# A change to a kernel

A Trainium2 kernel in Tile for eight cores. Each change is traced through the code before it is run; then its result is given, and at the end why.

## The inputs

From the reference program:

~~~python
kernel_name = 'mk_macaron_d1_jaxref_r8_a60bdd'
~~~

The reference program's inputs, by name, type and shape, before any split over the cores:

~~~text
L0_attn_x: bfloat16 [1, 2048, 128]
L0_attn_wq: bfloat16 [128, 128]
L0_attn_w_down: bfloat16 [128, 64]
L0_attn_wk_up: bfloat16 [64, 128]
L0_attn_wv_up: bfloat16 [64, 128]
L0_attn_wo: bfloat16 [128, 128]
L0_ffn_in_proj_w: bfloat16 [384, 128]
L0_ffn_in_proj_b: bfloat16 [384]
L0_ffn_out_proj_w: bfloat16 [128, 128]
L0_ffn_out_proj_b: bfloat16 [128]
L0_ffn_ln1_g: bfloat16 [128]
L0_ffn_ln1_b: bfloat16 [128]
L0_ffn_ln2_g: bfloat16 [128]
L0_ffn_ln2_b: bfloat16 [128]
L0_ffn_wg: bfloat16 [128, 8]
L0_ffn_w1: bfloat16 [8, 128, 512]
L0_ffn_b1: bfloat16 [8, 512]
L0_ffn_w2: bfloat16 [8, 512, 128]
L0_ffn_b2: bfloat16 [8, 128]
~~~

## The kernel

This version passes the check below.

~~~python
import numpy as np
import ml_dtypes
import concourse.bass as bass
from concourse import mybir
from contextlib import ExitStack
BF = mybir.dt.bfloat16
F32 = mybir.dt.float32
U32 = mybir.dt.uint32
ALU = mybir.AluOpType
AF = mybir.ActivationFunctionType
ALL = [list(range(8))]
CORES = ("core_a", "core_b", "hbm")
SCALE = float(1.0 / np.sqrt(np.float32(8.0)))
def input_shard_spec():
    return {
        "L0_ffn_w1": (CORES, None, None),
        "L0_ffn_w2": (CORES, None, None),
        "L0_ffn_b1": (CORES, None),
        "L0_ffn_b2": (CORES, None),
    }
def _shared_table():
    p = np.arange(128)
    ident = np.eye(128)
    center = np.eye(128) - 1.0 / 128
    both = []
    for j in (p % 4, p // 2 % 4):
        both.append(((j[:, None] == j[None]) & (p[:, None] < p[None])).astype(float))
        both.append((j[:, None] == np.arange(4)[None]).astype(float))
    perm = np.zeros((128, 128))
    perm[p, p // 8 * 8 + p % 4 * 2 + p // 4 % 2] = 1
    head = (p[:, None] // 8 % 8 == np.arange(8)[None]).astype(float)
    iota = np.tile(np.arange(8.0), (128, 1))
    return np.concatenate([ident, center, both[0], both[2], perm, both[1], both[3], head, iota], 1).astype(np.float32)
def _core_table():
    p = np.arange(128)
    inv = 1.0 / 10000.0 ** (np.arange(0, 8, 2, dtype=np.float32) / 8)
    freq = inv[(p % 8) // 2]
    out = np.zeros((8, 128, 896), np.float32)
    for c in range(8):
        for a in range(2):
            tok = ((4 * a + p % 4) * 256 + 32 * c + p // 4).astype(np.float32)
            ang = (tok[None] * freq[:, None]).astype(np.float32)
            out[c, :, a * 256 : a * 256 + 128] = np.cos(ang)
            out[c, :, a * 256 + 128 : a * 256 + 256] = np.sin(ang)
        out[c, 0, 512:640] = np.where(p // 16 > c, -30000.0, 0.0)
        out[c, 64, 512:640] = out[c, 0, 512:640]
        for f, jj in enumerate((p % 4, p // 2 % 4)):
            for r in range(8):
                for j in range(4):
                    out[c, r * 4 + j, 640 + 128 * f : 768 + 128 * f] = (j < jj) | ((j == jj) & (r < c))
    return out
def kernel(tc, ins, outs):
    nc = tc.nc
    I = {k.replace("L0_ffn_", "").replace("L0_attn_", "a_"): v for k, v in ins.items()}
    out = outs[0]
    bf = ml_dtypes.bfloat16
    shared_d = nc.inline_tensor(_shared_table().astype(bf), name="shared_tab")
    core_d = nc.inline_tensor(_core_table().astype(bf), name="core_tab")
    with ExitStack() as es:
        wp = es.enter_context(tc.sbuf_pool(name="wp", bufs=1))
        sp = es.enter_context(tc.sbuf_pool(name="sp", bufs=2))
        pp = es.enter_context(tc.sbuf_pool(name="pp", bufs=6))
        psS = es.enter_context(tc.psum_pool(name="psS", bufs=3))
        psA = es.enter_context(tc.psum_pool(name="psA", bufs=1))
        psM = es.enter_context(tc.psum_pool(name="psM", bufs=1))
        def W(shape, dt=BF, name=None):
            return wp.tile(shape, dt, name=name)
        def M(dt=F32, wide=True):
            n = 512 if dt == F32 else 1024
            if wide:
                return psS.tile([128, 2 * n], dt, name="S", tag="S")
            return psM.tile([128, n], dt, name="m", tag="m")
        sh = W([128, 664], BF, "sh")
        nc.scalar.dma_start(out=sh[:], in_=shared_d[:, :])
        ident, center, perm = sh[:, 0:128], sh[:, 128:256], sh[:, 512:640]
        before = sh[:, 256:384], sh[:, 384:512]
        page = sh[:, 640:644], sh[:, 644:648]
        head, iota = sh[:, 648:656], sh[:, 656:664]
        wv_s, ow_s = W([128, 128], BF, "wv_s"), W([128, 128], BF, "ow_s")
        nc.scalar.dma_start(out=ow_s[:], in_=I["out_proj_w"][:, :])
        nc.scalar.dma_start(out=wv_s[:], in_=I["in_proj_w"][256:384, :])
        w1_s, w2_s = W([128, 512], BF, "w1_s"), W([128, 4, 128], BF, "w2_s")
        nc.scalar.dma_start(out=w1_s[:], in_=I["w1"][0])
        nc.scalar.dma_start(out=w2_s[:], in_=I["w2"][0].rearrange("(f p) k -> p f k", p=128))
        nc.scalar.preload_act_table_set("natural_log_exp_and_others")
        pid = nc.sync.partition_id()
        xv = I["a_x"][0].rearrange("(a j r i) d -> r a i j d", a=2, r=8, i=32)
        x_in = []
        for a in range(2):
            t = W([128, 128], BF, f"x{a}")
            nc.sync.dma_start(out=t[:], in_=xv[bass.ds(pid, 1), a])
            x_in.append(t)
        ct = W([128, 896], BF, "ct")
        nc.sync.dma_start(out=ct[:], in_=core_d[bass.ds(pid, 1)].rearrange("o p f -> (o p) f"))
        maskK, prior = ct[:, 512:640], (ct[:, 640:768], ct[:, 768:896])
        rowsA, rowsB = W([128, 128], BF, "rowsA"), W([128, 128], BF, "rowsB")
        nc.vector.memset(rowsA[:], 0.0)
        nc.vector.memset(rowsB[:], 0.0)
        nc.gpsimd.dma_start(out=rowsA[0:1, :], in_=I["in_proj_b"][256:384].unsqueeze(0))
        nc.gpsimd.dma_start(out=rowsA[1:2, :], in_=I["out_proj_b"][:].unsqueeze(0))
        nc.gpsimd.dma_start(out=rowsA[2:3, :], in_=I["ln1_g"][:].unsqueeze(0))
        nc.gpsimd.dma_start(out=rowsA[3:4, :], in_=I["ln1_b"][:].unsqueeze(0))
        nc.gpsimd.dma_start(out=rowsB[0:4, :], in_=I["b1"][0].rearrange("(f p) -> f p", p=128))
        nc.gpsimd.dma_start(out=rowsB[4:5, :], in_=I["b2"][:, :])
        nc.gpsimd.dma_start(out=rowsB[5:6, :], in_=I["ln2_g"][:].unsqueeze(0))
        nc.gpsimd.dma_start(out=rowsB[6:7, :], in_=I["ln2_b"][:].unsqueeze(0))
        wg_s = W([128, 8], BF, "wg_s")
        nc.sync.dma_start(out=wg_s[:], in_=I["wg"][:, :])
        wq_s, wd_s = W([128, 128], BF, "wq_s"), W([128, 64], BF, "wd_s")
        wkv_s, wo_s = W([64, 2, 128], BF, "wkv_s"), W([128, 128], BF, "wo_s")
        nc.sync.dma_start(out=wd_s[:], in_=I["a_w_down"][:, :])
        nc.sync.dma_start(out=wkv_s[:, 0, :], in_=I["a_wk_up"][:, :])
        nc.sync.dma_start(out=wkv_s[:, 1, :], in_=I["a_wv_up"][:, :])
        nc.sync.dma_start(out=wq_s[:], in_=I["a_wq"][:, :])
        nc.sync.dma_start(out=wo_s[:], in_=I["a_wo"][:, :])
        eps = W([128, 1], F32, "eps")
        nc.vector.memset(eps[:], 1e-5)
        mhalf = W([128, 1], F32, "mhalf")
        nc.vector.memset(mhalf[:], -0.5)
        ones = W([128, 128], BF, "ones")
        nc.vector.memset(ones[:], 1.0)
        onesH = W([128, 4, 32], BF, "onesH")
        nc.vector.memset(onesH[:], 0.0)
        for hh in range(4):
            nc.vector.memset(onesH[:, hh, 8 * hh : 8 * hh + 8], 1.0)
        ident32 = W([128, 128], F32, "ident32")
        nc.vector.tensor_copy(ident32[:], ident)
        center32 = W([128, 128], F32, "center32")
        nc.vector.tensor_copy(center32[:], center)
        perm32 = W([128, 128], F32, "perm32")
        iota32 = W([128, 8], U32, "iota32")
        nc.vector.tensor_copy(iota32[:], iota)
        W12all = W([128, 8, 128], BF, "W12all")
        b12all = W([128, 8, 128], BF, "b12all")
        Call = [[W([128, 8], BF, f"C{f}{a}") for a in range(2)] for f in range(2)]
        Kall = [W([128, 8, 128], BF, f"K{a}") for a in range(2)]
        Vall = [W([128, 8, 128], BF, f"V{a}") for a in range(2)]
        Fall = [W([64, 8, 2, 128], BF, f"F{a}") for a in range(2)]
        nc.vector.memset(b12all[:], 0.0)
        for f in range(2):
            for a in range(2):
                nc.vector.memset(Call[f][a][:], 0.0)
        shared_outs = [W12all, b12all, *Call[0], *Call[1], *Kall, *Vall, *Fall]
        cc = es.enter_context(
            tc.collective(replica_groups=ALL, shared_outs=[t[:] for t in shared_outs], sems=12)
        )
        sem_of = {id(t): cc.sems[n] for n, t in enumerate(shared_outs)}
        def gather(dst, src, pattern, to=None, **kw):
            s = sem_of[id(dst)]
            inc = 0
            for t, f in zip(to or [dst[:]], src if isinstance(src, list) else [src]):
                inc += cc.remote_dma_broadcast_einops(t, f, remote_sem=s, repeat=pattern, **kw)
            cc.wait_inc(s, inc, acquire=[dst[:]])
        Qf = [W([128, 2, 4, 128], BF, f"Qf{a}") for a in range(2)]
        Vp = [W([128, 8, 4, 4, 32], BF, f"Vp{a}") for a in range(2)]
        nc.vector.memset(Vp[0][:], 0.0)
        nc.gpsimd.memset(Vp[1][:].rearrange("p x g h c -> p (x g h c)").bitcast(F32), 0.0)
        owT_p = M(BF)
        nc.tensor.transpose(owT_p[:, 0:128], ow_s[:], ident)
        owT = W([128, 128], BF, "owT")
        nc.vector.tensor_copy(owT[:], owT_p[:, 0:128])
        wf_p = M()
        nc.tensor.matmul(wf_p[:, 0:128], wv_s[:], owT[:], start=True, stop=True)
        G = W([128, 128], F32, "G")
        nc.vector.tensor_tensor(G[:], wf_p[:, 0:128], ident32[:], op=ALU.add)
        M1_p = M()
        nc.tensor.matmul(M1_p[:, 0:128], center32[:], G[:], start=True, stop=True)
        M1 = W([128, 128], F32, "M1")
        nc.vector.tensor_copy(M1[:], M1_p[:, 0:128])
        rowsA_p = M(BF)
        nc.tensor.transpose(rowsA_p[:, 0:128], rowsA[:], ident)
        cols = W([128, 4], F32, "cols")
        nc.vector.tensor_copy(cols[:], rowsA_p[:, 0:4])
        bvb = W([128, 1], BF, "bvb")
        nc.vector.tensor_copy(bvb[:], rowsA_p[:, 0:1])
        g1c, b1c = cols[:, 2:3], cols[:, 3:4]
        def row(rows, n):
            return ident[:, n : n + 1].to_broadcast([128, 128]), rows[:]
        bias_p = M()
        nc.tensor.matmul(bias_p[:, 0:128], bvb[:].to_broadcast([128, 128]), owT[:], start=True, stop=False)
        nc.tensor.matmul(bias_p[:, 0:128], *row(rowsA, 1), start=False, stop=True)
        biasbc = W([128, 128], F32, "biasbc")
        nc.scalar.copy(biasbc[:], bias_p[:, 0:128])
        wg32 = W([128, 8], F32, "wg32")
        w12, b12 = W([128, 128], BF, "w12"), W([1, 128], BF, "b12")
        rep = W([128, 4, 128], F32, "rep")
        g1b, b1b, g2h, b2h = (rep[:, n, :] for n in range(4))
        wqk = W([128, 4, 128], BF, "wqk")
        wvv = W([128, 128], BF, "wvv")
        def setup():
            w1T_p = M(BF)
            for f in range(4):
                nc.tensor.transpose(w1T_p[:, f * 128 : f * 128 + 128], w1_s[:, f * 128 : f * 128 + 128], ident)
            w1T = W([128, 512], BF, "w1T")
            nc.scalar.copy(w1T[:], w1T_p[:, 0:512])
            yield
            w12_p = M()
            for f in range(4):
                nc.tensor.matmul(w12_p[:, 0:128], w1T[:, f * 128 : f * 128 + 128], w2_s[:, f, :], start=f == 0, stop=f == 3)
            nc.scalar.copy(w12[:], w12_p[:, 0:128])
            gather(W12all, w12[:], "R p f -> S p R f")
            nc.vector.tensor_copy(wg32[:], wg_s[:])
            yield
            colB_p = M(BF)
            nc.tensor.transpose(colB_p[:, 0:128], rowsB[:], ident)
            colsb = W([128, 4], BF, "colsb")
            nc.scalar.copy(colsb[:], colB_p[:, 0:4])
            b12_p = M()
            for f in range(4):
                nc.tensor.matmul(b12_p[0:1, 0:128], colsb[:, f : f + 1], w2_s[:, f, :], start=f == 0, stop=False)
            nc.tensor.matmul(b12_p[0:1, 0:128], ident[:, 4:5], rowsB[:], start=False, stop=True)
            nc.scalar.copy(b12[:], b12_p[0:1, 0:128])
            gather(b12all, b12[:], "R p f -> S p R f", to=[b12all[0:1]])
            yield
            rep_p = M()
            for n, src in enumerate((row(rowsA, 2), row(rowsA, 3), row(rowsB, 5), row(rowsB, 6))):
                nc.tensor.matmul(rep_p[:, n * 128 : n * 128 + 128], *src, start=True, stop=True)
            nc.scalar.copy(rep[:, 0:2, :].rearrange("p a b -> p (a b)"), rep_p[:, 0:256])
            nc.scalar.mul(rep[:, 2:4, :].rearrange("p a b -> p (a b)"), rep_p[:, 256:512], 0.5)
            yield
            wdT_p = M(BF)
            nc.tensor.transpose(wdT_p[0:64, 0:128], wd_s[:], ident)
            wdT = W([64, 128], BF, "wdT")
            nc.scalar.copy(wdT[:], wdT_p[0:64, 0:128])
            wkv_p = M()
            nc.tensor.matmul(wkv_p[:, 0:256], wdT[:], wkv_s[:].rearrange("p a b -> p (a b)"), start=True, stop=True)
            nc.scalar.copy(wvv[:], wkv_p[:, 128:256])
            nc.scalar.copy(wqk[:, 0, :], wkv_p[:, 0:128])
            nc.scalar.copy(wqk[:, 2, :], wq_s[:])
            yield
            for w in (0, 2):
                pair = lambda n: wqk[:, n, :].rearrange("p (m two) -> p m two", two=2)
                nc.scalar.mul(pair(w + 1)[:, :, 0], pair(w)[:, :, 1], -1.0)
                nc.scalar.copy(pair(w + 1)[:, :, 1], pair(w)[:, :, 0])
            yield
        def stats(src, nm, pool):
            s6 = sp.tile([128, 6], F32, name="s6")
            nc.vector.bn_stats(s6[:], src)
            mv = sp.tile([128, 2], F32, name="mv" + nm)
            nc.vector.bn_aggr(mv[:], s6[:])
            r = sp.tile([128, 1], F32, name="r" + nm)
            if pool:
                nc.gpsimd.tensor_tensor(r[:], mv[:, 1:2], eps[:], op=ALU.add)
                nc.gpsimd.tensor_tensor(r[:], r[:], mhalf[:], op=ALU.pow)
            else:
                nc.scalar.activation(r[:], mv[:, 1:2], AF.Ln, bias=eps[:])
                nc.scalar.activation(r[:], r[:], AF.Exp, scale=-0.5)
            return mv[:, 0:1], r[:]
        def ffn(f, a, xin, idn, dst, shadow, pool):
            def m(dt=F32):
                return M(dt, wide=not shadow)
            def copy(o, i):
                if shadow:
                    nc.vector.tensor_copy(o, i)
                else:
                    nc.scalar.copy(o, i)
            xT_p = m(BF if idn is ident else F32)
            nc.tensor.transpose(xT_p[:, 0:128], xin, idn)
            xT = sp.tile([128, 128], F32, name="xT")
            copy(xT[:], xT_p[:, 0:128])
            _, r0 = stats(xin, "0", pool in (1, 3))
            yield
            z = m()
            nc.tensor.matmul(z[:, 0:128], xT[:], M1[:], start=True, stop=True)
            u = sp.tile([128, 128], F32, name="u")
            nc.vector.scalar_tensor_tensor(u[:], z[:, 0:128], r0, biasbc[:], op0=ALU.mult, op1=ALU.add)
            m1, r1 = stats(u[:], "1", pool in (1, 3))
            n1 = sp.tile([128, 128], F32, name="n1")
            nc.vector.tensor_scalar(n1[:], u[:], m1, r1, op0=ALU.subtract, op1=ALU.mult)
            yield
            nT_p = m()
            nc.tensor.transpose(nT_p[:, 0:128], n1[:], ident32[:])
            yT = sp.tile([128, 128], F32, name="yT")
            nc.vector.tensor_scalar(yT[:], nT_p[:, 0:128], g1c, b1c, op0=ALU.mult, op1=ALU.add)
            yTb = sp.tile([128, 128], BF, name="yTb")
            (nc.vector.tensor_copy if pool in (1, 3) else nc.scalar.copy)(yTb[:], yT[:])
            yield
            lg = m()
            nc.tensor.matmul(lg[:, 0:8], yT[:], wg32[:], start=True, stop=True)
            mx = sp.tile([128, 8], F32, name="mx")
            nc.vector.max(mx[:], lg[:, 0:8])
            ix = sp.tile([128, 8], U32, name="ix")
            nc.vector.max_index(ix[:], mx[:], lg[:, 0:8])
            oh = sp.tile([128, 8], BF, name="oh")
            nc.vector.tensor_tensor(oh[:], iota32[:], ix[:, 0:1].to_broadcast([128, 8]), op=ALU.is_equal)
            nmx = sp.tile([128, 1], F32, name="nmx")
            nc.vector.tensor_scalar(nmx[:], mx[:, 0:1], -1.0, None, op0=ALU.mult)
            ex = sp.tile([128, 8], F32, name="ex")
            es_ = sp.tile([128, 1], F32, name="es_")
            nc.scalar.activation(ex[:], lg[:, 0:8], AF.Exp, bias=nmx[:], accum_out=es_[:])
            y1 = sp.tile([128, 128], F32, name="y1")
            nc.gpsimd.tensor_tensor(y1[:], n1[:], g1b, op=ALU.mult)
            nc.gpsimd.tensor_tensor(y1[:], y1[:], b1b, op=ALU.add)
            yield
            cnt = m()
            nc.tensor.matmul(cnt[0:4, 0:8], page[f], oh[:], start=True, stop=True)
            cs = sp.tile([4, 8], BF, name="cs")
            nc.vector.tensor_copy(cs[:], cnt[0:4, 0:8])
            gather(Call[f][a], cs[:], "R p f -> S (R p) f", to=[Call[f][a][0:32]])
            gate = sp.tile([128, 1], F32, name="gate")
            nc.vector.reciprocal(gate[:], es_[:])
            yield
            xb = sp.tile([128, 128], F32, name="xb")
            nc.gpsimd.tensor_tensor(xb[:], xin, b2h, op=ALU.add)
            pm = sp.tile([128, 8, 128], BF, name="pm")
            for h in range(2):
                P = m()
                nc.tensor.matmul(P[:, 0:512], yTb[:], W12all[:, 4 * h : 4 * h + 4, :].rearrange("p e k -> p (e k)"), start=True, stop=False)
                nc.tensor.matmul(P[:, 0:512], ones[:], b12all[:, 4 * h : 4 * h + 4, :].rearrange("p e k -> p (e k)"), start=False, stop=True)
                nc.vector.tensor_tensor(
                    pm[:, 4 * h : 4 * h + 4, :],
                    P[:, 0:512].rearrange("p (e k) -> p e k", e=4),
                    oh[:, 4 * h : 4 * h + 4].unsqueeze(2).to_broadcast([128, 4, 128]),
                    op=ALU.mult,
                )
                yield
            osel_p = m()
            for e in range(8):
                nc.tensor.matmul(osel_p[:, 0:128], ident, pm[:, e, :], start=e == 0, stop=e == 7)
            if shadow:
                osel = sp.tile([128, 128], F32, name="osel")
                nc.vector.tensor_copy(osel[:], osel_p[:, 0:128])
                osel = osel[:]
            else:
                osel = osel_p[:, 0:128]
            yield
            loc = m()
            nc.tensor.matmul(loc[:, 0:8], before[f], oh[:], start=True, stop=False)
            if a == 1:
                nc.tensor.matmul(loc[:, 0:8], ones[:], Call[f][0][:], start=False, stop=False)
            nc.tensor.matmul(loc[:, 0:8], prior[f], Call[f][a][:], start=False, stop=True)
            kj = sp.tile([128, 8], F32, name="kj")
            keep = sp.tile([128, 1], F32, name="keep")
            nc.vector.scalar_tensor_tensor(kj[:], loc[:, 0:8], 256.0, oh[:], op0=ALU.is_lt, op1=ALU.mult, accum_out=keep[:])
            gk = sp.tile([128, 1], F32, name="gk")
            nc.vector.tensor_tensor(gk[:], keep[:], gate[:], op=ALU.mult)
            u2 = sp.tile([128, 128], F32, name="u2")
            nc.vector.scalar_tensor_tensor(u2[:], osel, gk[:], y1[:], op0=ALU.mult, op1=ALU.add)
            yield
            m2, r2 = stats(u2[:], "2", pool >= 2)
            t = sp.tile([128, 128], F32, name="t")
            nc.vector.scalar_tensor_tensor(t[:], u2[:], m2, g2h, op0=ALU.subtract, op1=ALU.mult)
            nc.vector.scalar_tensor_tensor(dst, t[:], r2, xb[:], op0=ALU.mult, op1=ALU.add)
            yield
        x1 = [W([128, 128], F32, f"x1{a}") for a in range(2)]
        x2 = [W([128, 128], F32, f"x2{a}") for a in range(2)]
        y3 = [W([128, 128], BF, f"y3{a}") for a in range(2)]
        def qkv(a, shadow):
            def m(dt=F32):
                return M(dt, wide=not shadow)
            m3, r3 = stats(x1[a][:], "3", shadow)
            xn = sp.tile([128, 128], BF, name="xn")
            nc.vector.tensor_scalar(xn[:], x1[a][:], m3, r3, op0=ALU.subtract, op1=ALU.mult)
            xT_p = m(BF)
            nc.tensor.transpose(xT_p[:, 0:128], xn[:], ident)
            xnT = sp.tile([128, 128], BF, name="xnT")
            nc.vector.tensor_copy(xnT[:], xT_p[:, 0:128])
            yield
            qk_p = m()
            for w in range(4):
                nc.tensor.matmul(qk_p[:, w * 128 : w * 128 + 128], wqk[:, w, :], xnT[:], start=True, stop=True)
            cs_ = ct[:, a * 256 : a * 256 + 256]
            abk = sp.tile([128, 256], F32, name="abk")
            nc.vector.tensor_tensor(abk[:], qk_p[:, 0:256], cs_, op=ALU.mult)
            kx = sp.tile([128, 128], BF, name="kx")
            nc.vector.tensor_tensor(kx[:], abk[:, 0:128], abk[:, 128:256], op=ALU.add)
            gather(Kall[a], kx[:], "R p t -> S p R t")
            abq = sp.tile([128, 256], F32, name="abq")
            nc.vector.tensor_tensor(abq[:], qk_p[:, 256:512], cs_, op=ALU.mult)
            qx = sp.tile([128, 4, 32], BF, name="qx")
            perm = lambda ap: ap.rearrange("p (i j) -> p j i", j=4)
            nc.vector.tensor_tensor(qx[:], perm(abq[:, 0:128]), perm(abq[:, 128:256]), op=ALU.add)
            yield
            v_p = m()
            nc.tensor.matmul(v_p[:, 0:128], xnT[:], wvv[:], start=True, stop=True)
            v = sp.tile([128, 128], BF, name="v")
            if shadow:
                nc.vector.tensor_copy(v[:], v_p[:, 0:128])
            else:
                nc.scalar.copy(v[:], v_p[:, 0:128])
            gather(Vall[a], v[:], "R (i jh) f -> S (R i) jh f", sizes={"jh": 8, "i": 16})
            for gl in range(2):
                nc.vector.tensor_tensor(
                    Qf[a][:, gl, :, :],
                    qx[:].rearrange("p j i -> p (j i)").unsqueeze(1).to_broadcast([128, 4, 128]),
                    head[:, 4 * gl : 4 * gl + 4].unsqueeze(2).to_broadcast([128, 4, 128]),
                    op=ALU.mult,
                )
            yield
            flat = Vp[a][:].rearrange("p x g h c -> p (x g) (h c)")
            vsrc = Vall[a][:].rearrange("p x (g c) -> p (x g) c", g=4)
            for hh in range(4):
                nc.vector.tensor_copy(flat[:, :, 40 * hh : 40 * hh + 8], vsrc[:, :, 8 * hh : 8 * hh + 8])
            yield
        def attend(a, fill):
            acc = psA.tile([128, 2, 128], F32, name="acc")
            blocks = [(b, j, h) for b in range(a + 1) for j in range(4) for h in range(2)]
            units = []
            two = []
            for blk in blocks:
                b, j, h = blk
                nj = 4 - j if b == a else 4
                if nj >= 3:
                    units.append(([(blk, 0), (blk, 2)], nj * 128, 1, []))
                    units.append(([(blk, 1), (blk, 3)], nj * 128, 1, [blk]))
                elif nj == 2:
                    units.append(([(blk, g) for g in (0, 1, 2, 3)], 256, 2, [blk]))
                else:
                    two.append(blk)
                    if len(two) == 2:
                        units.append(([(bk, g) for g in range(4) for bk in two], 128, 4, list(two)))
            where = {}
            started = []
            def qk(unit):
                pieces, n, per, _ = unit
                S = psS.tile([128, 2, 512], F32, name="S", tag="S")
                half = len(pieces) // 2
                for step in range(2):
                    for q0 in range(half):
                        for q in (q0, q0 + half):
                            blk, g = pieces[q]
                            b, j, h = blk
                            diag = b == a
                            if step and not diag:
                                continue
                            rows = slice(0, 64) if g < 2 else slice(64, 128)
                            dst = S[:, q // per, (q % per) * n : (q % per) * n + n]
                            if step == 0:
                                nc.tensor.matmul(
                                    dst,
                                    Kall[b][rows].rearrange("p r (i x) -> p (r i) x", x=8)[:, :, 4 * h + j],
                                    Qf[a][rows, g % 2, :, 32 * (j if diag else 0) : 128],
                                    start=q % per == 0,
                                    stop=not diag,
                                    skip_group_check=True,
                                )
                            else:
                                nc.tensor.matmul(
                                    dst.rearrange("p (h c) -> p h c", h=4)[:, :, 0:32],
                                    maskK[rows],
                                    ones[rows].rearrange("p (h c) -> p h c", h=4),
                                    start=False,
                                    stop=True,
                                    skip_group_check=True,
                                )
                P = pp.tile([128, 2, 512], BF, name="P")
                nc.scalar.activation(P[:, :, 0 : per * n], S[:, :, 0 : per * n], AF.Exp, scale=SCALE)
                for q, (blk, g) in enumerate(pieces):
                    where[(blk, g)] = P[:, q // per, (q % per) * n : (q % per) * n + n]
            def pv(blk):
                b, j, h = blk
                j0 = j if b == a else 0
                for which in range(2):
                    for hh in range(4):
                        for g in range(4):
                            src = where[(blk, g)].rearrange("p (h c) -> p h c", h=4)[:, hh, :]
                            lhsT = Vp[b][:, 4 * h + j, g, hh, :] if which == 0 else onesH[:, hh, :]
                            nc.tensor.matmul(
                                acc[32 * g : 32 * g + 32, which, 32 * j0 : 128],
                                lhsT,
                                src,
                                start=not started and which == 0 and hh == 0,
                                stop=blk == blocks[-1] and which == 1 and hh == 3,
                                skip_group_check=True,
                            )
                started.append(blk)
            lag = 3
            for n in range(len(units) + lag):
                if n < len(units):
                    qk(units[n])
                if n >= lag:
                    for blk in units[n - lag][3]:
                        pv(blk)
                fill()
            R = sp.tile([128, 128], F32, name="R")
            nc.vector.reciprocal(R[:], acc[:, 1, :])
            On = sp.tile([128, 128], BF, name="On")
            nc.vector.tensor_tensor(
                On[:].rearrange("p (i j two) -> p j i two", j=4, two=2),
                acc[:, 0, :].rearrange("p (j i two) -> p j i two", j=4, two=2),
                R[:].rearrange("p (j i two) -> p j i two", j=4, two=2),
                op=ALU.mult,
            )
            at_p = M(wide=False)
            nc.tensor.matmul(at_p[:, 0:128], perm32[:], x1[a][:], start=True, stop=False)
            nc.tensor.matmul(at_p[:, 0:128], On[:], wo_s[:], start=False, stop=True)
            nc.vector.tensor_copy(x2[a][:], at_p[:, 0:128])
        def finish(a):
            gather(Fall[a], y3[a][:], "R (ij two) f -> S ij R two f", sizes={"two": 2})
            ov = out[0].rearrange("(a j r i two) d -> a i j r (two d)", a=2, r=8, i=16, two=2)
            nc.sync.dma_start(out=ov[a], in_=Fall[a][:].rearrange("p r two d -> p r (two d)"))
        nc.vector.tensor_copy(perm32[:], perm)
        def run(gen):
            for _ in gen:
                pass
        def chain(*gens):
            for g in gens:
                yield from g
        def zipped(g0, g1, lead):
            n = 0
            for _ in g0:
                n += 1
                if n > lead:
                    next(g1, None)
        first = chain(ffn(0, 0, x_in[0][:], ident, x1[0][:], False, 0), qkv(0, False))
        second = chain(ffn(0, 1, x_in[1][:], ident, x1[1][:], True, 2), qkv(1, True))
        prep = setup()
        next(first)
        next(prep)
        next(prep)
        next(first)
        next(prep)
        next(prep)
        second = chain(prep, second)
        zipped(first, second, 0)
        attend(0, lambda: next(second, None))
        run(second)
        third = ffn(1, 0, x2[0][:], ident32[:], y3[0][:], True, 3)
        attend(1, lambda: next(third, None))
        run(third)
        finish(0)
        run(ffn(1, 1, x2[1][:], ident32[:], y3[1][:], False, 0))
        finish(1)
~~~

## The check

Each version is built for the chip and then run in the instruction-level simulator with its race detector on. The run must end, and the outputs must be finite and agree with the reference within bounds. A version can fail by a data race, a semaphore race, a deadlock, NaN or inf, wrong values, a read of memory that it has not written, or a refusal by the build. The simulator fills memory that was never written with NaN and refuses most reads of bytes that still belong to an earlier tile. Tile gives a tile its slot at its first write; tiles of one tag take their slots in the order in which the code first writes them, while other ready work may be reordered; a deadlock over slots is found when the kernel is built.

## Change 1, to the kernel above

~~~diff
--- before.py
+++ after.py
@@ -93,13 +93,13 @@
         ct = W([128, 896], BF, "ct")
         nc.sync.dma_start(out=ct[:], in_=core_d[bass.ds(pid, 1)].rearrange("o p f -> (o p) f"))
         maskK, prior = ct[:, 512:640], (ct[:, 640:768], ct[:, 768:896])
-        rowsA, rowsB = W([128, 128], BF, "rowsA"), W([128, 128], BF, "rowsB")
-        nc.vector.memset(rowsA[:], 0.0)
-        nc.vector.memset(rowsB[:], 0.0)
-        nc.gpsimd.dma_start(out=rowsA[0:1, :], in_=I["in_proj_b"][256:384].unsqueeze(0))
-        nc.gpsimd.dma_start(out=rowsA[1:2, :], in_=I["out_proj_b"][:].unsqueeze(0))
-        nc.gpsimd.dma_start(out=rowsA[2:3, :], in_=I["ln1_g"][:].unsqueeze(0))
-        nc.gpsimd.dma_start(out=rowsA[3:4, :], in_=I["ln1_b"][:].unsqueeze(0))
+        rowsO, rowsG, rowsB = (W([128, 128], BF, "rows" + n) for n in "OGB")
+        for t in (rowsO, rowsG, rowsB):
+            nc.vector.memset(t[:], 0.0)
+        nc.gpsimd.dma_start(out=rowsO[0:1, :], in_=I["in_proj_b"][256:384].unsqueeze(0))
+        nc.gpsimd.dma_start(out=rowsO[1:2, :], in_=I["out_proj_b"][:].unsqueeze(0))
+        nc.gpsimd.dma_start(out=rowsG[0:1, :], in_=I["ln1_g"][:].unsqueeze(0))
+        nc.gpsimd.dma_start(out=rowsG[1:2, :], in_=I["ln1_b"][:].unsqueeze(0))
         nc.gpsimd.dma_start(out=rowsB[0:4, :], in_=I["b1"][0].rearrange("(f p) -> f p", p=128))
         nc.gpsimd.dma_start(out=rowsB[4:5, :], in_=I["b2"][:, :])
         nc.gpsimd.dma_start(out=rowsB[5:6, :], in_=I["ln2_g"][:].unsqueeze(0))
@@ -123,20 +123,13 @@
         nc.vector.memset(onesH[:], 0.0)
         for hh in range(4):
             nc.vector.memset(onesH[:, hh, 8 * hh : 8 * hh + 8], 1.0)
-        ident32 = W([128, 128], F32, "ident32")
-        nc.vector.tensor_copy(ident32[:], ident)
-        center32 = W([128, 128], F32, "center32")
-        nc.vector.tensor_copy(center32[:], center)
-        perm32 = W([128, 128], F32, "perm32")
-        iota32 = W([128, 8], U32, "iota32")
-        nc.vector.tensor_copy(iota32[:], iota)
         W12all = W([128, 8, 128], BF, "W12all")
         b12all = W([128, 8, 128], BF, "b12all")
         Call = [[W([128, 8], BF, f"C{f}{a}") for a in range(2)] for f in range(2)]
         Kall = [W([128, 8, 128], BF, f"K{a}") for a in range(2)]
         Vall = [W([128, 8, 128], BF, f"V{a}") for a in range(2)]
         Fall = [W([64, 8, 2, 128], BF, f"F{a}") for a in range(2)]
-        nc.vector.memset(b12all[:], 0.0)
+        nc.gpsimd.memset(b12all[:].rearrange("p e k -> p (e k)").bitcast(F32), 0.0)
         for f in range(2):
             for a in range(2):
                 nc.vector.memset(Call[f][a][:], 0.0)
@@ -155,38 +148,48 @@
         Vp = [W([128, 8, 4, 4, 32], BF, f"Vp{a}") for a in range(2)]
         nc.vector.memset(Vp[0][:], 0.0)
         nc.gpsimd.memset(Vp[1][:].rearrange("p x g h c -> p (x g h c)").bitcast(F32), 0.0)
-        owT_p = M(BF)
-        nc.tensor.transpose(owT_p[:, 0:128], ow_s[:], ident)
+        ident32 = W([128, 128], F32, "ident32")
+        nc.vector.tensor_copy(ident32[:], ident)
+        center32 = W([128, 128], F32, "center32")
+        nc.vector.tensor_copy(center32[:], center)
+        perm32 = W([128, 128], F32, "perm32")
+        nc.gpsimd.tensor_copy(perm32[:], perm)
+        iota32 = W([128, 8], U32, "iota32")
+        nc.vector.tensor_copy(iota32[:], iota)
         owT = W([128, 128], BF, "owT")
-        nc.vector.tensor_copy(owT[:], owT_p[:, 0:128])
-        wf_p = M()
-        nc.tensor.matmul(wf_p[:, 0:128], wv_s[:], owT[:], start=True, stop=True)
-        G = W([128, 128], F32, "G")
-        nc.vector.tensor_tensor(G[:], wf_p[:, 0:128], ident32[:], op=ALU.add)
-        M1_p = M()
-        nc.tensor.matmul(M1_p[:, 0:128], center32[:], G[:], start=True, stop=True)
         M1 = W([128, 128], F32, "M1")
-        nc.vector.tensor_copy(M1[:], M1_p[:, 0:128])
-        rowsA_p = M(BF)
-        nc.tensor.transpose(rowsA_p[:, 0:128], rowsA[:], ident)
-        cols = W([128, 4], F32, "cols")
-        nc.vector.tensor_copy(cols[:], rowsA_p[:, 0:4])
-        bvb = W([128, 1], BF, "bvb")
-        nc.vector.tensor_copy(bvb[:], rowsA_p[:, 0:1])
-        g1c, b1c = cols[:, 2:3], cols[:, 3:4]
+        cols = W([128, 2], F32, "cols")
+        biasbc = W([128, 128], F32, "biasbc")
+        g1c, b1c = cols[:, 0:1], cols[:, 1:2]
         def row(rows, n):
             return ident[:, n : n + 1].to_broadcast([128, 128]), rows[:]
-        bias_p = M()
-        nc.tensor.matmul(bias_p[:, 0:128], bvb[:].to_broadcast([128, 128]), owT[:], start=True, stop=False)
-        nc.tensor.matmul(bias_p[:, 0:128], *row(rowsA, 1), start=False, stop=True)
-        biasbc = W([128, 128], F32, "biasbc")
-        nc.scalar.copy(biasbc[:], bias_p[:, 0:128])
         wg32 = W([128, 8], F32, "wg32")
         w12, b12 = W([128, 128], BF, "w12"), W([1, 128], BF, "b12")
         rep = W([128, 4, 128], F32, "rep")
         g1b, b1b, g2h, b2h = (rep[:, n, :] for n in range(4))
         wqk = W([128, 4, 128], BF, "wqk")
         wvv = W([128, 128], BF, "wvv")
+        def fold():
+            owT_p = M(BF)
+            nc.tensor.transpose(owT_p[:, 0:128], ow_s[:], ident)
+            nc.vector.tensor_copy(owT[:], owT_p[:, 0:128])
+            wf_p = M()
+            nc.tensor.matmul(wf_p[:, 0:128], wv_s[:], owT[:], start=True, stop=True)
+            G = W([128, 128], F32, "G")
+            nc.vector.tensor_tensor(G[:], wf_p[:, 0:128], ident32[:], op=ALU.add)
+            yield
+            rowsO_p = M(BF)
+            nc.tensor.transpose(rowsO_p[:, 0:128], rowsO[:], ident)
+            bvb = W([128, 1], BF, "bvb")
+            nc.scalar.copy(bvb[:], rowsO_p[:, 0:1])
+            M1_p = M()
+            nc.tensor.matmul(M1_p[:, 0:128], center32[:], G[:], start=True, stop=True)
+            nc.vector.tensor_copy(M1[:], M1_p[:, 0:128])
+            bias_p = M()
+            nc.tensor.matmul(bias_p[:, 0:128], bvb[:].to_broadcast([128, 128]), owT[:], start=True, stop=False)
+            nc.tensor.matmul(bias_p[:, 0:128], *row(rowsO, 1), start=False, stop=True)
+            nc.scalar.copy(biasbc[:], bias_p[:, 0:128])
+            yield
         def setup():
             w1T_p = M(BF)
             for f in range(4):
@@ -199,8 +202,11 @@
                 nc.tensor.matmul(w12_p[:, 0:128], w1T[:, f * 128 : f * 128 + 128], w2_s[:, f, :], start=f == 0, stop=f == 3)
             nc.scalar.copy(w12[:], w12_p[:, 0:128])
             gather(W12all, w12[:], "R p f -> S p R f")
-            nc.vector.tensor_copy(wg32[:], wg_s[:])
-            yield
+            rowsG_p = M(BF)
+            nc.tensor.transpose(rowsG_p[:, 0:128], rowsG[:], ident)
+            nc.scalar.copy(cols[:], rowsG_p[:, 0:2])
+            yield
+            nc.scalar.copy(wg32[:], wg_s[:])
             colB_p = M(BF)
             nc.tensor.transpose(colB_p[:, 0:128], rowsB[:], ident)
             colsb = W([128, 4], BF, "colsb")
@@ -213,7 +219,7 @@
             gather(b12all, b12[:], "R p f -> S p R f", to=[b12all[0:1]])
             yield
             rep_p = M()
-            for n, src in enumerate((row(rowsA, 2), row(rowsA, 3), row(rowsB, 5), row(rowsB, 6))):
+            for n, src in enumerate((row(rowsG, 0), row(rowsG, 1), row(rowsB, 5), row(rowsB, 6))):
                 nc.tensor.matmul(rep_p[:, n * 128 : n * 128 + 128], *src, start=True, stop=True)
             nc.scalar.copy(rep[:, 0:2, :].rearrange("p a b -> p (a b)"), rep_p[:, 0:256])
             nc.scalar.mul(rep[:, 2:4, :].rearrange("p a b -> p (a b)"), rep_p[:, 256:512], 0.5)
@@ -233,11 +239,13 @@
                 nc.scalar.mul(pair(w + 1)[:, :, 0], pair(w)[:, :, 1], -1.0)
                 nc.scalar.copy(pair(w + 1)[:, :, 1], pair(w)[:, :, 0])
             yield
-        def stats(src, nm, pool):
+        def moments(src, nm):
             s6 = sp.tile([128, 6], F32, name="s6")
             nc.vector.bn_stats(s6[:], src)
             mv = sp.tile([128, 2], F32, name="mv" + nm)
             nc.vector.bn_aggr(mv[:], s6[:])
+            return mv
+        def rsqrt(mv, nm, pool):
             r = sp.tile([128, 1], F32, name="r" + nm)
             if pool:
                 nc.gpsimd.tensor_tensor(r[:], mv[:, 1:2], eps[:], op=ALU.add)
@@ -245,12 +253,14 @@
             else:
                 nc.scalar.activation(r[:], mv[:, 1:2], AF.Ln, bias=eps[:])
                 nc.scalar.activation(r[:], r[:], AF.Exp, scale=-0.5)
-            return mv[:, 0:1], r[:]
+            return r[:]
         def ffn(f, a, xin, idn, dst, shadow, pool):
             def m(dt=F32):
                 return M(dt, wide=not shadow)
+            def rstd(mv, nm, bit):
+                return rsqrt(mv, nm, pool & bit)
             def copy(o, i):
-                if shadow:
+                if shadow and f:
                     nc.vector.tensor_copy(o, i)
                 else:
                     nc.scalar.copy(o, i)
@@ -258,25 +268,34 @@
             nc.tensor.transpose(xT_p[:, 0:128], xin, idn)
             xT = sp.tile([128, 128], F32, name="xT")
             copy(xT[:], xT_p[:, 0:128])
-            _, r0 = stats(xin, "0", pool in (1, 3))
+            mv0 = moments(xin, "0")
+            yield
+            r0 = rstd(mv0, "0", 1)
             yield
             z = m()
             nc.tensor.matmul(z[:, 0:128], xT[:], M1[:], start=True, stop=True)
+            yield
             u = sp.tile([128, 128], F32, name="u")
             nc.vector.scalar_tensor_tensor(u[:], z[:, 0:128], r0, biasbc[:], op0=ALU.mult, op1=ALU.add)
-            m1, r1 = stats(u[:], "1", pool in (1, 3))
+            mv1 = moments(u[:], "1")
+            m1 = mv1[:, 0:1]
+            yield
+            r1 = rstd(mv1, "1", 1)
+            yield
             n1 = sp.tile([128, 128], F32, name="n1")
             nc.vector.tensor_scalar(n1[:], u[:], m1, r1, op0=ALU.subtract, op1=ALU.mult)
             yield
             nT_p = m()
             nc.tensor.transpose(nT_p[:, 0:128], n1[:], ident32[:])
+            yield
             yT = sp.tile([128, 128], F32, name="yT")
             nc.vector.tensor_scalar(yT[:], nT_p[:, 0:128], g1c, b1c, op0=ALU.mult, op1=ALU.add)
-            yTb = sp.tile([128, 128], BF, name="yTb")
-            (nc.vector.tensor_copy if pool in (1, 3) else nc.scalar.copy)(yTb[:], yT[:])
             yield
             lg = m()
             nc.tensor.matmul(lg[:, 0:8], yT[:], wg32[:], start=True, stop=True)
+            yTb = sp.tile([128, 128], BF, name="yTb")
+            (nc.vector.tensor_copy if pool == 3 else nc.scalar.copy)(yTb[:], yT[:])
+            yield
             mx = sp.tile([128, 8], F32, name="mx")
             nc.vector.max(mx[:], lg[:, 0:8])
             ix = sp.tile([128, 8], U32, name="ix")
@@ -285,38 +304,53 @@
             nc.vector.tensor_tensor(oh[:], iota32[:], ix[:, 0:1].to_broadcast([128, 8]), op=ALU.is_equal)
             nmx = sp.tile([128, 1], F32, name="nmx")
             nc.vector.tensor_scalar(nmx[:], mx[:, 0:1], -1.0, None, op0=ALU.mult)
+            yield
             ex = sp.tile([128, 8], F32, name="ex")
             es_ = sp.tile([128, 1], F32, name="es_")
             nc.scalar.activation(ex[:], lg[:, 0:8], AF.Exp, bias=nmx[:], accum_out=es_[:])
-            y1 = sp.tile([128, 128], F32, name="y1")
-            nc.gpsimd.tensor_tensor(y1[:], n1[:], g1b, op=ALU.mult)
-            nc.gpsimd.tensor_tensor(y1[:], y1[:], b1b, op=ALU.add)
-            yield
             cnt = m()
             nc.tensor.matmul(cnt[0:4, 0:8], page[f], oh[:], start=True, stop=True)
             cs = sp.tile([4, 8], BF, name="cs")
             nc.vector.tensor_copy(cs[:], cnt[0:4, 0:8])
             gather(Call[f][a], cs[:], "R p f -> S (R p) f", to=[Call[f][a][0:32]])
-            gate = sp.tile([128, 1], F32, name="gate")
-            nc.vector.reciprocal(gate[:], es_[:])
-            yield
+            y1 = sp.tile([128, 128], F32, name="y1")
+            nc.gpsimd.tensor_tensor(y1[:], n1[:], g1b, op=ALU.mult)
+            nc.gpsimd.tensor_tensor(y1[:], y1[:], b1b, op=ALU.add)
             xb = sp.tile([128, 128], F32, name="xb")
             nc.gpsimd.tensor_tensor(xb[:], xin, b2h, op=ALU.add)
+            yield
             pm = sp.tile([128, 8, 128], BF, name="pm")
-            for h in range(2):
-                P = m()
+            def experts(h):
+                P = M(F32, wide=f == 0 or not shadow)
                 nc.tensor.matmul(P[:, 0:512], yTb[:], W12all[:, 4 * h : 4 * h + 4, :].rearrange("p e k -> p (e k)"), start=True, stop=False)
                 nc.tensor.matmul(P[:, 0:512], ones[:], b12all[:, 4 * h : 4 * h + 4, :].rearrange("p e k -> p (e k)"), start=False, stop=True)
+                return P
+            def chosen(h, P):
                 nc.vector.tensor_tensor(
                     pm[:, 4 * h : 4 * h + 4, :],
                     P[:, 0:512].rearrange("p (e k) -> p e k", e=4),
                     oh[:, 4 * h : 4 * h + 4].unsqueeze(2).to_broadcast([128, 4, 128]),
                     op=ALU.mult,
                 )
+            P0 = experts(0)
+            gate = sp.tile([128, 1], F32, name="gate")
+            nc.vector.reciprocal(gate[:], es_[:])
+            yield
+            if f == 0 or not shadow:
+                P1 = experts(1)
+                chosen(0, P0)
                 yield
+            else:
+                chosen(0, P0)
+                yield
+                P1 = experts(1)
+                yield
+            chosen(1, P1)
+            yield
             osel_p = m()
             for e in range(8):
                 nc.tensor.matmul(osel_p[:, 0:128], ident, pm[:, e, :], start=e == 0, stop=e == 7)
+            yield
             if shadow:
                 osel = sp.tile([128, 128], F32, name="osel")
                 nc.vector.tensor_copy(osel[:], osel_p[:, 0:128])
@@ -329,6 +363,7 @@
             if a == 1:
                 nc.tensor.matmul(loc[:, 0:8], ones[:], Call[f][0][:], start=False, stop=False)
             nc.tensor.matmul(loc[:, 0:8], prior[f], Call[f][a][:], start=False, stop=True)
+            yield
             kj = sp.tile([128, 8], F32, name="kj")
             keep = sp.tile([128, 1], F32, name="keep")
             nc.vector.scalar_tensor_tensor(kj[:], loc[:, 0:8], 256.0, oh[:], op0=ALU.is_lt, op1=ALU.mult, accum_out=keep[:])
@@ -336,10 +371,13 @@
             nc.vector.tensor_tensor(gk[:], keep[:], gate[:], op=ALU.mult)
             u2 = sp.tile([128, 128], F32, name="u2")
             nc.vector.scalar_tensor_tensor(u2[:], osel, gk[:], y1[:], op0=ALU.mult, op1=ALU.add)
-            yield
-            m2, r2 = stats(u2[:], "2", pool >= 2)
+            mv2 = moments(u2[:], "2")
+            m2 = mv2[:, 0:1]
+            yield
+            r2 = rstd(mv2, "2", 2)
             t = sp.tile([128, 128], F32, name="t")
             nc.vector.scalar_tensor_tensor(t[:], u2[:], m2, g2h, op0=ALU.subtract, op1=ALU.mult)
+            yield
             nc.vector.scalar_tensor_tensor(dst, t[:], r2, xb[:], op0=ALU.mult, op1=ALU.add)
             yield
         x1 = [W([128, 128], F32, f"x1{a}") for a in range(2)]
@@ -348,17 +386,28 @@
         def qkv(a, shadow):
             def m(dt=F32):
                 return M(dt, wide=not shadow)
-            m3, r3 = stats(x1[a][:], "3", shadow)
+            mv3 = moments(x1[a][:], "3")
+            m3 = mv3[:, 0:1]
+            yield
+            r3 = rsqrt(mv3, "3", shadow)
+            yield
             xn = sp.tile([128, 128], BF, name="xn")
             nc.vector.tensor_scalar(xn[:], x1[a][:], m3, r3, op0=ALU.subtract, op1=ALU.mult)
+            yield
             xT_p = m(BF)
             nc.tensor.transpose(xT_p[:, 0:128], xn[:], ident)
+            yield
             xnT = sp.tile([128, 128], BF, name="xnT")
             nc.vector.tensor_copy(xnT[:], xT_p[:, 0:128])
             yield
             qk_p = m()
             for w in range(4):
                 nc.tensor.matmul(qk_p[:, w * 128 : w * 128 + 128], wqk[:, w, :], xnT[:], start=True, stop=True)
+            v_p = None
+            if not shadow:
+                v_p = m()
+                nc.tensor.matmul(v_p[:, 0:128], xnT[:], wvv[:], start=True, stop=True)
+            yield
             cs_ = ct[:, a * 256 : a * 256 + 256]
             abk = sp.tile([128, 256], F32, name="abk")
             nc.vector.tensor_tensor(abk[:], qk_p[:, 0:256], cs_, op=ALU.mult)
@@ -371,8 +420,10 @@
             perm = lambda ap: ap.rearrange("p (i j) -> p j i", j=4)
             nc.vector.tensor_tensor(qx[:], perm(abq[:, 0:128]), perm(abq[:, 128:256]), op=ALU.add)
             yield
-            v_p = m()
-            nc.tensor.matmul(v_p[:, 0:128], xnT[:], wvv[:], start=True, stop=True)
+            if shadow:
+                v_p = m()
+                nc.tensor.matmul(v_p[:, 0:128], xnT[:], wvv[:], start=True, stop=True)
+                yield
             v = sp.tile([128, 128], BF, name="v")
             if shadow:
                 nc.vector.tensor_copy(v[:], v_p[:, 0:128])
@@ -489,7 +540,6 @@
             gather(Fall[a], y3[a][:], "R (ij two) f -> S ij R two f", sizes={"two": 2})
             ov = out[0].rearrange("(a j r i two) d -> a i j r (two d)", a=2, r=8, i=16, two=2)
             nc.sync.dma_start(out=ov[a], in_=Fall[a][:].rearrange("p r two d -> p r (two d)"))
-        nc.vector.tensor_copy(perm32[:], perm)
         def run(gen):
             for _ in gen:
                 pass
@@ -502,22 +552,25 @@
                 n += 1
                 if n > lead:
                     next(g1, None)
-        first = chain(ffn(0, 0, x_in[0][:], ident, x1[0][:], False, 0), qkv(0, False))
-        second = chain(ffn(0, 1, x_in[1][:], ident, x1[1][:], True, 2), qkv(1, True))
-        prep = setup()
-        next(first)
-        next(prep)
-        next(prep)
-        next(first)
-        next(prep)
-        next(prep)
-        second = chain(prep, second)
-        zipped(first, second, 0)
-        attend(0, lambda: next(second, None))
-        run(second)
-        third = ffn(1, 0, x2[0][:], ident32[:], y3[0][:], True, 3)
-        attend(1, lambda: next(third, None))
-        run(third)
-        finish(0)
-        run(ffn(1, 1, x2[1][:], ident32[:], y3[1][:], False, 0))
-        finish(1)
+        E = mybir.EngineType
+        with tc.manual_schedule(engines={E.PE, E.Activation, E.DVE, E.Pool}):
+            first = chain(ffn(0, 0, x_in[0][:], ident, x1[0][:], False, 0), qkv(0, False))
+            second = chain(ffn(0, 1, x_in[1][:], ident, x1[1][:], True, 2), qkv(1, True))
+            prep = chain(fold(), setup())
+            def go(order):
+                for ch in order:
+                    next({"a": first, "b": second, "s": prep}[ch], None)
+            go("asaasasasasbasbsabasbabab")
+            while next(prep, prep) is not prep:
+                pass
+            done = object()
+            while next(first, done) is not done:
+                next(second, None)
+            attend(0, lambda: next(second, None))
+            run(second)
+            third = ffn(1, 0, x2[0][:], ident32[:], y3[0][:], True, 3)
+            attend(1, lambda: next(third, None))
+            run(third)
+            finish(0)
+            run(ffn(1, 1, x2[1][:], ident32[:], y3[1][:], False, 0))
+            finish(1)
~~~

### Trace

1. The hunks, in order.
 - Row loads: `rowsA` is split into `rowsO` (in_proj_b, out_proj_b) and `rowsG` (ln1_g, ln1_b). Each of the three row tiles is zeroed in full first.
 - Constants: `ident32`, `center32`, `perm32` and `iota32` move below the `Vp` memsets, and `perm32` is now copied by GpSimd. `b12all` is zeroed on GpSimd through an F32 view.
 - Folding: the owT / G / M1 / cols / biasbc block becomes the generator `fold()`, with two yields. `cols` shrinks to 2 columns and is filled in `setup()`.
 - `setup()`: a `rowsG` transpose is added, `wg32` moves to ScalarE, and the row indices change.
 - `stats` is split into `moments` and `rsqrt`.
 - `ffn`: many new yields; the `P` tiles come from `psS` when `f == 0 or not shadow`.
 - `qkv`: new yields; `v_p` is taken early when not shadow.
 - Driver: everything runs under `tc.manual_schedule(engines={PE, Activation, DVE, Pool})`, in the order `go("asaasasasasbasbsabasbabab")`.

2. Row loads. `for t in (rowsO, rowsG, rowsB): nc.vector.memset(t[:], 0.0)` writes 128x128 of each before the row DMAs. The `fold()` transpose of `rowsO` and the `setup()` transpose of `rowsG` therefore read written bytes. `row(rowsO, 1)` selects out_proj_b, and `row(rowsG, 0)` and `row(rowsG, 1)` select ln1_g and ln1_b. Column 0 of `rowsO_p` is in_proj_b, which is what `bvb` wants. `g1c, b1c = cols[:, 0:1], cols[:, 1:2]` matches `rowsG_p[:, 0:2]`. The indices agree.

3. Constants. `b12all` is [128, 8, 128] BF, 1024 elements per partition, so the F32 view has 512 words, and a zero word is two bf16 zeros. `perm32` is copied SBUF to SBUF by GpSimd, so no PSUM operand reaches that engine; the Trainium skill's PSUM page forbids one. At that point `perm` is `sh[:, 512:640]`, because the lambda named `perm` is local to `qkv`. The first reader is `at_p` in `attend`, far later. Legal and ordered.

4. `fold()`, by yields.
 - Part 1: `owT_p`, the copy into `owT`, `wf_p`, `G`, then `yield`.
 - Part 2: `rowsO_p`, `bvb`, `M1_p`, `nc.vector.tensor_copy(M1[:], M1_p[:, 0:128])`, `bias_p`, `nc.scalar.copy(biasbc[:], ...)`, then `yield`.
 
 `prep = chain(fold(), setup())`, so s1 and s2 are these parts. The `setup()` parts follow: s3 w1T, s4 W12all and `cols`, s5 `wg32` and b12, s6 `rep`, s7 wkv, s8 the pairs. `M1 = W([128, 128], F32, "M1")` outside only names the tile; no memset follows. The sole write of `M1` is in s2.

5. `ffn(0, 0, ...)`, by yields.
 - a1: transpose, `xT`, `mv0 = moments(xin, "0")`, `yield`.
 - a2: `r0 = rstd(mv0, "0", 1)`, `yield`.
 - a3: `z = m()` and `nc.tensor.matmul(z[:, 0:128], xT[:], M1[:], start=True, stop=True)`, `yield`.
 - a4: `u` reads `z`, `r0` and `biasbc`.
 - a5 is r1, a6 n1, a7 nT, a8 yT (reads `cols`), a9 lg (reads `wg32`), a10 the maximum and one-hot, a11 the count and y1 (reads `g1b`, `b1b`).
 
 Does each read come after its write in the order string?

6. The string by position: 1 a, 2 s, 3 a, 4 a, 5 s, 6 a, 7 s, 8 a, 9 s, 10 a, 11 s, 12 b, 13 a, 14 s, 15 b, 16 s, 17 a, 18 b, 19 a, 20 s, 21 b, 22 a, 23 b, 24 a, 25 b. The s steps sit at 2, 5, 7, 9, 11, 14, 16, 20. The a steps sit at 1, 3, 4, 6, 8, 10, 13, 17, 19, 22, 24.
 - a3 is at position 4. Only s1 has run by then, at position 2.
 - s2, the writer of `M1`, is at position 5.
 
 So the matmul into `z` is issued with `M1[:]` as its moving operand before any line has written `M1`.

7. Could something else order them the right way? Dependencies follow the order in which the code issues accesses: a read issued before the write has no producer, and the later `tensor_copy` into `M1` becomes a write after that read. The four engines are also placed under a manual schedule, and on PE the `z` matmul precedes the `M1_p` matmul that feeds `M1`. Is there an alternative writer under that name? The printed lines show one `nc.vector.tensor_copy(M1[:], ...)`, inside s2, and no memset. Before the change the straight-line code wrote `M1` ahead of the generators; that is the write which moved. `M1` also has no slot yet, since a slot comes with the first write. The read is thus of memory never written, on every schedule.

8. The other moved reads.
 - `biasbc`, written in s2 at 5, is first read in a4 at 6.
 - `cols`, s4 at 9, is read in a8 at 17.
 - `wg32`, s5 at 11, is read in a9 at 19.
 - `rep`, s6 at 14, is read in a11 at 24.
 - The second half reads `M1` in b3 at 18.
 - `wqk` and `wvv` come from s7 at 16 and s8 at 20, before any `qkv`.
 
 Only a3 is misplaced.

9. PSUM slots. `psS` has three slots of 4 KiB (two banks), and `psA` and `psM` take one bank each, 8 in all. At position 4 `z` takes a slot that it keeps until `u` at 6, while s2 at 5 first-writes `rowsO_p`, `M1_p` and `bias_p`. With `z` held, the remaining slots can serve those three if a freed slot is reused as it frees: `rowsO_p` is released by the `bvb` copy. If slots were handed out strictly in rotation, `bias_p` would land on `z`'s slot, and `u` waits for `biasbc`, which would be a cycle. The printed lines do not show which rule the pool follows, so this remains only possible.

10. `experts` with `shadow` and `f == 1` uses the single `psM` slot: `chosen(0, P0)` reads P0 before `P1 = experts(1)` is written, so the slot frees. In `qkv` with `shadow` off, `qk_p` and `v_p` hold two of the three wide slots. The shadow `qkv` writes `v_p` only after the reads of `qk_p`. No new hold is seen there.

11. The pool bits. `pool & bit` for 0, 2, 3 gives, for bit 1, 0, 0, 1, and for bit 2, 0, 2, 2. The old tests `pool in (1, 3)` and `pool >= 2` give the same choices.

12. Weighing. The certain fault is step 6: at position 4 the `z` matmul reads `M1`, whose only write comes at position 5. It is met near the start of the program, ahead of any value comparison and independent of timing. The slot rotation of step 9 is only possible. Any NaN downstream would be a consequence of the unwritten read. The forecast is a failure by reading a tile that was never written.

Verdict before the run: it reads memory that it has not written, or goes out of bounds (chance of passing: 4 in 100).

### Result

The version read memory that it had not written, or went out of bounds.

~~~text
concourse.bass_interp.WorkerFailure: Worker process crashed during simulation: 1 (exit code 1), 2 (exit code 1), 3 (exit code 1), 5 (exit code 1), 6 (exit code 1), 7 (exit code 1), 8 (exit code 1)
Worker 1 raised RuntimeError: Attempt to read data for sbuf tensor M1_203 (id: 47) accessed memory that's uninitialized
(The other workers' errors are in this exception's `raised`, and on stderr.)
~~~

## Trying a fix

Step 6 already found this fault: `M1_203` in the message is the tile `M1`, read by the `z` matmul at position 4, one place before its only write at position 5. Exchanging those two letters keeps the fold interleaved and supplies the write first.

~~~diff
--- before.py
+++ after.py
@@ -561,5 +561,5 @@
                 for ch in order:
                     next({"a": first, "b": second, "s": prep}[ch], None)
-            go("asaasasasasbasbsabasbabab")
+            go("asasaasasasbasbsabasbabab")
             while next(prep, prep) is not prep:
                 pass
~~~

The second part of `fold()` now stands at position 4, so `M1` and `biasbc` are both written before a3 and a4; every later position is unchanged. `z` no longer holds a wide slot while `rowsO_p`, `M1_p` and `bias_p` take theirs. The remaining risk is a fault further on that the early stop hid; a slot cycle where `nT_p` is held over `rep_p`, `wdT_p` and `wkv_p` weighs little, since its reader needs none of them. Chance of passing: 88 in 100.

The patched version passed the check.

The run confirms that no unwritten read, slot deadlock, race or wrong value remains in the check; the patched version was not run on a chip. The exchange cures the fault and gives up nothing valid, since `z` needs `M1` anyway. The rest of the interleaving stays. Resuming `prep` twice before the string, and dropping two `s` from it, would be another place to mend it; no run tested that.

## Why change 1 failed

A generator's accesses are issued when it is resumed, and a read gains a producer only from a write issued earlier. The rule comes from the code's order and the message. Before the change, the straight-line setup wrote `M1` and `biasbc` ahead of every generator, so no resume order could misplace them. A chip would be harmed too (not run): the matmul would multiply by whatever bytes `M1`'s place holds, and `z` feeds the first FFN.

The trace in hindsight. Step 6 decided it, and its positions hold when recounted, as do the later pairs in step 8.

Step 9 left a slot cycle open because the pool's rule is not printed. The workers reached simulation, so the build found no slot deadlock in the failing version; that doubt is settled there.

To carry over. When straight-line setup moves into a generator interleaved by an order string, number the string's characters and check that each tile's write is issued before its first read, in an earlier resume or on an earlier line of the same one.
